# A change to a kernel

A Trainium2 kernel in raw Bass. Each change is traced through the code before it is run; then its result is given, and at the end why.

## The inputs

From the reference program:

~~~python
kernel_name = 'mk_gps_d2_gnn_r8_0a0a13'
~~~

The reference program's inputs, by name, type and shape:

~~~text
x: float32 [1024, 512]
src: int32 [32768]
dst: int32 [32768]
L0_gnn_W: float32 [512, 512]
L0_gnn_b: float32 [512]
L0_gnn_diffusion_weights: float32 [4]
L0_mix_Wq: float32 [512, 512]
L0_mix_Wk: float32 [512, 512]
L0_mix_Wv: float32 [512, 512]
L0_mix_W1: float32 [512, 512]
L0_mix_W2: float32 [512, 512]
L0_ffn_Wg: float32 [512, 8]
L0_ffn_W1: float32 [8, 512, 1024]
L0_ffn_b1: float32 [8, 1024]
L0_ffn_W2: float32 [8, 1024, 512]
L0_ffn_b2: float32 [8, 512]
L1_gnn_W_l: float32 [512, 512]
L1_gnn_W_r: float32 [512, 512]
L1_gnn_att: float32 [8, 64]
L1_gnn_bias: float32 [512]
L1_mix_qkv_weight: float32 [1536, 512]
L1_mix_proj_weight: float32 [512, 512]
L1_mix_proj_bias: float32 [512]
L1_ffn_gamma: float32 [512]
L1_ffn_beta: float32 [512]
L1_ffn_Wd: float32 [64, 128, 512]
L1_ffn_spline_bases: float32 [64, 128, 16]
L1_ffn_spline_slopes: float32 [64, 128, 16]
L1_ffn_Wu: float32 [64, 512, 128]
L1_ffn_scale: float32 [64]
~~~

## The kernel

This version passes the check below. Parts that the changes do not touch are left out, as marked.

~~~python
from contextlib import ExitStack, contextmanager
import concourse.bass as bass
from concourse import mybir
P = 128
N = 1024
D = 512
NT = N // P
KD = D // P
E = 32768
EC = E // P
CH = EC + NT
NG = N // P
NB = CH + NG
EP = NB * P
SEG = 16
BS = NB // SEG
SL = BS * P
# ... lines 18 to 26 left out
AX = mybir.AxisListType
class Chain:
    def __init__(self, eng, sem, base=0):
        self.eng, self.sem, self.base, self.n = eng, sem, base, 0
    def mark(self, ins):
        ins.then_inc(self.sem, 1)
        self.n += 1
        return self.n
    def then(self, ins):
        self.mark(ins)
        self.eng.wait_ge(self.sem, self.base + self.n)
class Mem:
    def __init__(self, nc, ctx, stage):
        self.nc, self.ctx, self.stage = nc, ctx, stage
    def sb(self, name, shape, dt=F32):
        return self.ctx.enter_context(self.nc.sbuf_tensor(f"{self.stage}_{name}", shape, dt))
    def ps(self, name, shape, dt=F32):
        return self.ctx.enter_context(self.nc.psum_tensor(f"{self.stage}_{name}", shape, dt))
    def sem(self, name):
        return self.nc.alloc_semaphore(name=f"{self.stage}_{name}")
# ... lines 47 to 51 left out
def constants(nc, k):
    with ExitStack() as ctx:
        m = Mem(nc, ctx, "const")
        made, laid = m.sem("made"), m.sem("laid")
        row = m.sb("row", [P, N], I32)
        with nc.Block() as block:
            @block.gpsimd
            def _(pool):
# ... lines 60 to 64 left out
                c.then(pool.affine_select(out=k.ident[:, :], in_=k.ident[:, :], compare_op=ALU.not_equal, fill=1.0,
                                          base=0, pattern=[[-1, P]], channel_multiplier=1))
                c.then(pool.affine_select(out=k.before[:, :], in_=k.ones[:, :], compare_op=ALU.is_gt, fill=0.0,
                                          base=0, pattern=[[1, P]], channel_multiplier=-1))
            @block.vector
            def _(dve):
# ... lines 71 to 78 left out
                c.mark(dve.tensor_scalar(k.later[:, :], k.before[:, :], -1.0, 1.0, ALU.mult, ALU.add))
                dve.wait_ge(laid, c.n)
                c.mark(dve.tensor_tensor(k.later[:, :], k.later[:, :], k.ident[:, :], ALU.subtract))
                c.mark(dve.tensor_scalar(k.notbefore_b[:, :], k.before[:, :], 1.0, None, ALU.subtract))
R = 32
TW = R * CH
SLICES = [slice(o, min(o + D, TW)) for o in range(0, TW, D)]
def radix_slots(nc, k, name, digit, slot, groups=None):
    with ExitStack() as ctx:
# ... lines 88 to 94 stand in the diff
        QS = 8
        if groups is not None:
            last, before, total, nblk, shift = (m.sb(x, [P, NG]) for x in ("last", "before", "total", "nblk", "shift"))
            total_i = m.sb("total_i", [P, NG], I32)
        with nc.Block() as block:
            @block.vector
            def _(dve):
                c = Chain(dve, steps)
                for q in range(0, R, QS):
                    shape = [P, QS, CH]
                    dve.tensor_tensor(hot[:, q:q + QS, :], digit[:, :].unsqueeze(1).broadcast_to(shape),
                                      k.iota16[:, q:q + QS].unsqueeze(2).broadcast_to(shape), ALU.is_equal).then_inc(made, 1)
                dve.wait_ge(free, len(SLICES))
                c.then(dve.tensor_tensor_scan(run[:, :], run[:, :], k.ones[:, 0:1].broadcast_to([P, TW]), 0.0, ALU.add, ALU.mult))
                if groups is not None:
# ... lines 110 to 117 left out
                    c.then(dve.tensor_tensor_scan(groups[:, :], nblk[:, :], k.ones[:, 0:NG], 0.0, ALU.add, ALU.mult))
                    c.then(dve.tensor_tensor(shift[:, :], groups[:, :], nblk[:, :], ALU.subtract))
                    c.then(dve.tensor_scalar(shift[:, :], shift[:, :], float(P), None, ALU.mult))
                    c.then(dve.tensor_tensor(shift[:, :], shift[:, :], before[:, :], ALU.subtract))
                    for g in range(NG):
                        c.mark(dve.tensor_scalar(run[:, g * W:(g + 1) * W], run[:, g * W:(g + 1) * W], shift[:, g:g + 1],
                                                 None, ALU.add))
                    dve.wait_ge(steps, c.n)
# ... lines 126 to 141 stand in the diff
                    pe.wait_ge(made, (here.stop - 1) // (QS * CH) + 1)
                    if j >= 4:
                        pe.wait_ge(free, j - 3)
                    pe.matmul(bank[j % 4][:, 0:here.stop - here.start], k.ones_b[:, :], flat(hot)[:, here],
                              start=True, stop=True).then_inc(full, 1)
                pe.wait_ge(free, len(SLICES))
                for j, here in enumerate(SLICES):
# ... lines 149 to 153 left out
            def _(act):
                for j, here in enumerate(SLICES):
                    act.wait_ge(full, j + 1)
                    act.activation(run[:, here], bank[j % 4][:, 0:here.stop - here.start], ACT.Copy).then_inc(free, 1)
def place(nc, k, name, slot, values, outs, width):
    with ExitStack() as ctx:
# ... lines 160 to 171 left out
        zeroed, parted, laid, laid2, far, used, steps = (m.sem(x) for x in (
            "zeroed", "parted", "laid", "laid2", "far", "used", "steps"))
        with nc.Block() as block:
            @block.vector
            def _(dve):
# ... lines 177 to 183 left out
                def lay(n, u):
# ... lines 185 to 188 left out
                    dve.tensor_scalar(blocks[:, u, 0:width], k.iota16[:, 0:width], at_block[:, bass.ds(n, 1)], None,
                                      ALU.is_equal).then_inc(laid, 1)
# ... lines 191 to 199 left out
                dve.wait_ge(used, CH)
# ... lines 201 to 217 left out
            def _(pe):
# ... lines 219 to 221 left out
                with pe.Fori(0, CH // U) as t:
                    for u in range(U):
                        pe.wait_ge(laid, U * t + u + 1)
# ... lines 225 to 230 left out
def sort_edges(nc, k, src, dst, keys_t):
    with ExitStack() as ctx:
        m = Mem(nc, ctx, "sort")
        dst_i = m.sb("dst_i", [P, CH], I32)
        src_i = m.sb("src_i", [P, EC], I32)
        srcf = m.sb("srcf", [P, CH])
        dstf = m.sb("dstf", [P, CH])
        key = m.sb("key", [P, CH])
        digit = m.sb("digit", [P, CH], F16)
        slot = m.sb("slot", [P, CH])
# ... lines 241 to 248 stand in the diff
        with nc.Block() as block:
            @block.sync
            def _(sp):
                sp.dma_start(dst_i[:, 0:EC], dst.rearrange("(p c) -> p c", p=P)).then_inc(loaded, 16)
                sp.dma_start(src_i[:, :], src.rearrange("(p c) -> p c", p=P)).then_inc(loaded, 16)
# ... lines 254 to 266 left out
        radix_slots(nc, k, "low", digit, slot)
        place(nc, k, "placel", slot, (srcf, key), (src2, key2), CH)
        with nc.Block() as block:
            @block.vector
            def _(dve):
                c = Chain(dve, second)
                c.then(dve.tensor_scalar(dst_i[:, :], key2[:, :], -1.0, None, ALU.add))
                c.then(dve.tensor_scalar(dst_i[:, :], dst_i[:, :], SHIFT, None, ALU.arith_shift_right))
# ... lines 275 to 280 stand in the diff
            @block.tensor
            def _(pe):
                for i in range(BS):
                    t = pe.transpose(keyp[:, i * P:(i + 1) * P], k.key[:, i::BS], k.ident[:, :])
                t.then_inc(turned, 1)
            @block.vector
            def _(dve):
# ... lines 288 to 292 left out
                dve.wait_ge(turned, 1)
                dve.tensor_copy(keyrow[:, :], keyp[:, 0:SL]).then_inc(copied, 1)
# ... lines 295 to 302 left out
            def _(sp):
                row = keys_t.rearrange("(a n) -> a n", a=1)
                sp.wait_ge(guarded, 2)
                sp.dma_start(row[:, 0:1], guard[:, 0:1]).then_inc(stored, 16)
                sp.dma_start(row[:, EP + 1:EP + 2], guard[:, 1:2]).then_inc(stored, 16)
                sp.wait_ge(copied, 1)
                sp.dma_start(keys_t[1:EP + 1].rearrange("(s n) -> s n", s=SEG), keyrow[:, :]).then_inc(stored, 16)
                sp.wait_ge(stored, 48)
# ... lines 311 to 315 left out
    k.ident = m.sb("ident", [P, P])
    k.ident_b = m.sb("ident_b", [P, P], BF16)
    k.ones = m.sb("ones", [P, P])
    k.ones_b = m.sb("ones_b", [P, P], BF16)
    k.before = m.sb("before", [P, P])
# ... lines 321 to 336 left out
    _, values = nc.values_load_multi_w_load_instructions(
        k.group_i[0:1, bass.ds(first, count)], engines=[mybir.EngineType.PE], min_val=0, max_val=(NG - 1) * D,
        skip_runtime_bounds_check_because="k.group_i is clamped to the last group where it is made")
    return values
def adjacency(nc, k, adj, rs):
    with ExitStack() as ctx:
# ... lines 343 to 347 left out
        turned, summed, steps = (m.sem(x) for x in ("turned", "summed", "steps"))
        with ExitStack() as inner:
            mi = Mem(nc, inner, "adjc")
            acc = mi.ps("acc", [P, NG * D])
            to = mi.sb("to", [P, NB * P], BF16)
            frm = mi.sb("frm", [P, U, D], BF16)
            with nc.Block() as block:
                @block.vector
                def _(dve):
# ... lines 357 to 363 left out
                    for h in range(2):
                        for u in range(U):
                            if h:
                                dve.wait_ge(used, NB * h)
                            onehots(u, u, h)
                        with dve.Fori(1, NB // U) as t:
                            for u in range(U):
                                dve.wait_ge(used, U * t + (u + 1 - U + NB * h))
                                onehots(U * t + u, u, h)
                        dve.wait_ge(used, NB * (h + 1))
# ... lines 374 to 377 left out
                def _(pe):
                    pe.wait_ge(zeroed, 1)
                    for h in range(2):
                        if h:
                            pe.wait_ge(capped, NG)
# ... lines 383 to 385 left out
                        with pe.Fori(0, NB // U) as t:
                            groups = block_groups(nc, k, U * t, U)
                            for u in range(U):
                                g = groups[u]
                                pe.wait_ge(made, U * t + u + (1 + NB * h))
# ... lines 391 to 395 left out
        with nc.Block() as block:
            @block.tensor
            def _(pe):
                for i in range(NT):
                    if i >= 2:
                        pe.wait_ge(summed, i - 1)
                    for j in range(NT):
                        t = pe.transpose(tp[:, i % 2, j * P:(j + 1) * P], cnt[:, j, i * P:(i + 1) * P], k.ident_b[:, :])
                    t.then_inc(turned, 1)
            @block.vector
            def _(dve):
                c = Chain(dve, steps)
                c.then(dve.tensor_scalar(two[:, :], k.ident[:, :], 2.0, None, ALU.mult))
                for i in range(NT):
                    here = slice(i * P, (i + 1) * P)
                    dve.wait_ge(turned, i + 1)
                    dve.tensor_tensor(both[:, i % 2, :], cnt[:, i, :], tp[:, i % 2, :], ALU.add).then_inc(summed, 1)
                    dve.wait_ge(summed, i + 1)
# ... lines 414 to 419 left out
def products(nc, name, count, produce, evacuate, width=D, dt=F32, ring=4, vector=True, scalar=True, before=None):
    with ExitStack() as ctx:
        m = Mem(nc, ctx, name)
        bank = [m.ps(f"bank{i}", [P, D if dt == F32 else 2 * D], dt) for i in range(ring)]
# ... lines 424 to 426 left out
        with nc.Block() as block:
            @block.tensor
            def _(pe):
                for n in range(count):
                    if n >= ring:
                        done = n - ring + 1
                        pe.wait_ge(free[(n - ring) % 2] if both else free[0], (done + 1) // 2 if both and (n - ring) % 2 == 0
                                   else done // 2 if both else done)
                    produce(pe, n, bank[n % ring]).then_inc(full, 1)
            def drain(eng, which):
                for n in range(count):
                    if not both or n % 2 == which:
                        eng.wait_ge(full, n + 1)
                        evacuate(eng, n, bank[n % ring]).then_inc(free[which if both else 0], 1)
# ... lines 441 to 446 stand in the diff
                def _(act):
                    drain(act, 1)
def copy(eng, out, in_):
    return eng.activation(out, in_, ACT.Copy) if isinstance(eng, bass.BassScalarEngine) else eng.tensor_copy(out, in_)
def accumulate(pe, bank, terms):
    for i, (lhsT, rhs) in enumerate(terms):
        last = pe.matmul(bank, lhsT, rhs, start=(i == 0), stop=(i == len(terms) - 1))
    return last
def turn(nc, k, name, src, dst):
    def produce(pe, n, bank):
        for c in range(KD):
            t = pe.transpose(bank[:, c * P:(c + 1) * P], src[:, n, c * P:(c + 1) * P], k.ident[:, :])
        return t
    products(nc, name, NT, produce, lambda eng, n, bank: copy(
        eng, dst[:, :, n * P:(n + 1) * P], bank[:, :].rearrange("p (c t) -> p c t", c=KD)))
def unturn(nc, k, name, src, dst):
    def produce(pe, n, bank):
        for c in range(KD):
            t = pe.transpose(bank[:, c * P:(c + 1) * P], src[:, c, n * P:(n + 1) * P], k.ident[:, :])
        return t
    products(nc, name, NT, produce, lambda eng, n, bank: copy(eng, dst[:, n, :], bank[:, :]))
def load(nc, name, pairs):
    with ExitStack() as ctx:
        landed = Mem(nc, ctx, name).sem("landed")
        with nc.Block() as block:
            @block.sync
            def _(sp):
# ... lines 474 to 479 stand in the diff
        stats = m.sb("stats", [P, NT, 6])
        mv = m.sb("mv", [P, NT, 2])
        v = m.sb("v", [P, NT])
        r = m.sb("r", [P, NT])
        w = m.sb("w", [P, NT])
        steps, var, root = m.sem("steps"), m.sem("var"), m.sem("root")
        with nc.Block() as block:
# ... lines 487 to 512 left out
            def _(act):
                act.wait_ge(var, 1)
                act.activation(r[:, :], v[:, :], ACT.Sqrt).then_inc(root, 1)
def softmax_rows(nc, name, x, rows, width, scale):
    with ExitStack() as ctx:
        m = Mem(nc, ctx, name)
        top = m.sb("top", [P, rows])
        total = m.sb("total", [P, rows])
        steps, raised, summed = m.sem("steps"), m.sem("raised"), m.sem("summed")
        with nc.Block() as block:
            @block.vector
            def _(dve):
                c = Chain(dve, steps)
                c.then(dve.tensor_reduce(top[:, :], x[:, :, :], AX.X, ALU.max))
                dve.tensor_scalar(top[:, :], top[:, :], -1.0, None, ALU.mult).then_inc(raised, 1)
                for i in range(rows):
                    dve.wait_ge(summed, i + 1)
                    c.then(dve.reciprocal(total[:, i:i + 1], total[:, i:i + 1]))
                    c.mark(dve.tensor_scalar(x[:, i, :], x[:, i, :], total[:, i:i + 1], scale, ALU.mult, ALU.mult))
            @block.scalar
            def _(act):
                act.wait_ge(raised, 1)
                for i in range(rows):
                    act.activation(x[:, i, :], x[:, i, :], ACT.Exp, bias=top[:, i:i + 1],
                                   accum_out=total[:, i:i + 1]).then_inc(summed, 1)
def chunks(w):
# ... lines 539 to 592 stand in the diff
        def halves(out, lhs, rhs, name, extra=None):
            products(nc, name, 2 * KD,
                     lambda pe, n, bank: accumulate(pe, bank[:, :], [
                         (lhs[:, c, (n // 2) * P:(n // 2 + 1) * P], rhs[:, c, (n % 2) * D:(n % 2 + 1) * D]) for c in range(KD)]),
                     lambda eng, n, bank: copy(eng, out[:, n // 2, (n % 2) * D:(n % 2 + 1) * D], bank[:, :])
                     if extra is None else eng.tensor_tensor(
                         out[:, n // 2, (n % 2) * D:(n % 2 + 1) * D], bank[:, :],
                         extra[:, n // 2, (n % 2) * D:(n % 2 + 1) * D], ALU.add), scalar=extra is None)
# ... lines 601 to 606 left out
        turn(nc, k, "mix0_qt", q, qt)
        products(nc, "mix0_c", KD, lambda pe, n, bank: accumulate(pe, bank[:, :], [
            (kk[:, i, n * P:(n + 1) * P], v[:, i, :]) for i in range(NT)]),
                 lambda eng, n, bank: copy(eng, context[:, n, :], bank[:, :]))
        yt, zt = kt, qt
        halves(yt, context, qt, "mix0_a", extra=xt)
        halves(zt, w[:, 3, :, :], yt, "mix0_1")
        products(nc, "mix0_2", NT,
# ... lines 615 to 621 stand in the diff
CT = CAP // P
T = 64
DH = P
GRID = 16
CL = 8
BT = 32
LB = P // BT
NL = (T * BT + N) // P
NBK = NL * LB
W_UP, W_BASE, W_SLOPE, W_SCALE = D, 2 * D, 2 * D + GRID, 2 * D + 2 * GRID
# ... lines 632 to 635 left out
class Signatures:
# ... lines 637 to 646 left out
        self.read, self.steps = m.sem("read"), m.sem("steps")
    def load(self, sp, e, again=True):
        if again:
            sp.wait_ge(self.read, e)
        sp.dma_start(self.w[:, :, :], self.v[:, bass.ds(e * self.G, self.G), 0:D]).then_inc(self.got, 16)
    def reduce(self, dve, e):
        dve.wait_ge(self.got, 16 * e + 16)
        dve.tensor_reduce(self.sums[:, bass.ds(e * (self.G * KD), self.G * KD)],
                          self.w[:, :, :].rearrange("p g (c h) -> p (g c) h", h=DH), AX.X, ALU.add).then_inc(self.read, 1)
# ... lines 656 to 664 left out
def expert_choice(nc, k, a, xt, scores_t, picks, chosen_i, gate):
    with ExitStack() as ctx:
# ... lines 667 to 670 left out
        top = m.sb("top", [P, NT])
        st = m.sb("st", [NE, N])
        sb = m.sb("sb", [P, NE, N])
# ... lines 674 to 688 left out
        loaded, logits, steps, exped, shifted, norm, turned = (m.sem(x) for x in (
            "loaded", "logits", "steps", "exped", "shifted", "norm", "turned"))
        copied, stored, spread, ranked, slots, staged, fetched, out = (m.sem(x) for x in (
            "copied", "stored", "spread", "ranked", "slots", "staged", "fetched", "out"))
        sent = [m.sem(f"sent{i}") for i in range(2)]
        with nc.Block() as block:
            @block.sync
            def _(sp):
                sp.dma_start(wg[:, :, :], chunks(a["L0_ffn_Wg"])).then_inc(loaded, 16)
                sp.wait_ge(copied, 2)
                sp.dma_start(scores_t, st[:, :]).then_inc(stored, 16)
                sp.wait_ge(stored, 16)
                for e in range(NE):
                    sp.dma_start(sb[:, e, :], scores_t[e:e + 1, :].broadcast_to([P, N])).then_inc(spread, 16)
# ... lines 703 to 713 left out
            def _(act):
                act.wait_ge(shifted, 1)
                act.activation(w[:, :, :], s[:, :, :], ACT.Exp).then_inc(exped, 1)
# ... lines 717 to 786 left out
            def _(sp):
                for t in range(CT):
                    sp.dma_start(back[:, :, t, :], picks.rearrange("(e t p) c -> p e t c", e=NE, p=P)[:, :, t, :]).then_inc(fetched, 16)
            @block.vector
            def _(dve):
                dve.wait_ge(fetched, 16 * CT)
                dve.tensor_copy(chosen_i[:, :, :], back[:, :, :, 0]).then_inc(out, 1)
                dve.tensor_copy(gate[:, :, :], back[:, :, :, 1]).then_inc(out, 1)
def experts(nc, k, a, rows, total, chosen_i, gate, sig):
    with ExitStack() as ctx:
# ... lines 797 to 805 left out
        R = 4
# ... lines 807 to 812 left out
        b_in, y_free, turned, laid, hidden, act_done, summed, weighed = (m.sem(x) for x in (
# ... lines 814 to 816 left out
        with nc.Block() as block:
            @block.sync
            def _(sp):
                def weights(e, b):
                    sp.dma_start(w1[:, b, :, :], a["L0_ffn_W1"][bass.ds(e, 1), :, :].rearrange("a (c p) f -> p (a c) f", p=P)).then_inc(w_in[b], 16)
                    sp.dma_start(w2[:, b, :, :], a["L0_ffn_W2"][bass.ds(e, 1), :, :].rearrange("a (c p) f -> p (a c) f", p=P)).then_inc(w_in[b], 16)
                    sp.dma_start(b2[:, b, :], a["L0_ffn_b2"][bass.ds(e, 1), :]).then_inc(w_in[b], 16)
# ... lines 824 to 914 left out
def layer0_ffn(nc, k, a, x1, xn, xt, sig):
    with ExitStack() as ctx:
# ... lines 917 to 920 left out
        total = nc.dram_tensor("expert_total", (N, D), F32).ap()
# ... lines 922 to 932 left out
def gat_gather(pool, tables, indices, idx, bufs, staged, got, free):
# ... lines 934 to 942 left out
    def step(n, i, more=True):
# ... lines 944 to 954 left out
def gat_scores(nc, k, a, xl_t, xr_t, alpha, xt, x2):
    with ExitStack() as ctx:
# ... lines 957 to 961 left out
        loaded, staged, free, steps = (m.sem(x) for x in ("loaded", "staged", "free", "steps"))
        got = [m.sem(f"got{i}") for i in range(RING)]
        mix = Layer1Mix(nc, ctx, k, a, xt, x2)
        with nc.Block() as block:
            @block.sync
            def _(sp):
                sp.dma_start(att[:, :], a["L1_gnn_att"].rearrange("(a h) c -> a (h c)", a=1).broadcast_to([P, D])).then_inc(loaded, 16)
                mix.load(sp)
            @block.gpsimd
            def _(pool):
                mix.constants(pool)
                gat_gather(pool, [xl_t, xr_t], [k.src_i, k.dst_i], idx, [left, right], staged, got, free)
            @block.tensor
            def _(pe):
                mix.multiply(pe)
            @block.scalar
            def _(act):
                mix.evacuate(act)
            @block.vector
            def _(dve):
                dve.sem_inc(free, RING)
                dve.wait_ge(loaded, 16)
                flat = lambda x, b: x[:, b, :, :].rearrange("p u d -> p (u d)")
                def add(b, full):
                    dve.wait_ge(got[b], 16 * 2 * LOT * full)
                    dve.tensor_tensor(flat(left, b), flat(left, b), flat(right, b), ALU.add).then_inc(steps, 1)
# ... lines 988 to 1016 left out
def segment_softmax(nc, k, keys_t, alpha):
    with ExitStack() as ctx:
# ... lines 1019 to 1025 left out
        run = m.sb("run", [P, SL])
# ... lines 1027 to 1032 left out
        bank = [m.ps(f"bank{i}", [P, D]) for i in range(2)]
        rows = m.ps("rows", [1, D])
        col = m.ps("col", [P, D])
        loaded, steps, turned, brought, rowed, summed, colled, shifted, exped = (m.sem(x) for x in (
# ... lines 1037 to 1040 left out
            def _(sp):
                for o in range(3):
                    v = keys_t[o:EP + o].rearrange("(s n) -> s n", s=SEG)
                    for h in range(H8):
                        sp.dma_start(raw[h * SEG:(h + 1) * SEG, o, :], v).then_inc(loaded, 16)
# ... lines 1046 to 1059 left out
            def _(act):
                act.wait_ge(shifted, 1)
                act.activation(al[:, :], al[:, :], ACT.Exp).then_inc(exped, 1)
# ... lines 1063 to 1103 left out
        turned, brought = m.sem("turned_b"), m.sem("brought_b")
        with nc.Block() as block:
            @block.tensor
            def _(pe):
                for i in range(BS):
                    if i >= 2:
                        pe.wait_ge(brought, i - 1)
                    pe.transpose(bank[i % 2][:, 0:P], al[:, i * P:(i + 1) * P], k.ident[:, :]).then_inc(turned, 1)
            @block.vector
            def _(dve):
                for i in range(BS):
                    dve.wait_ge(turned, i + 1)
                    dve.tensor_copy(lanes[:, i, :, :], bank[i % 2][:, 0:P].rearrange("p (h s) -> p h s", h=H8)).then_inc(brought, 1)
def gat_sum(nc, k, a, xl_t, alpha, xn, out):
    with ExitStack() as ctx:
# ... lines 1119 to 1127 left out
        acc = m.ps("acc", [P, NG * D])
        loaded, staged, free, ready, used, zeroed = (m.sem(x) for x in ("loaded", "staged", "free", "ready", "used", "zeroed"))
        steps, low, exped = (m.sem(x) for x in ("steps", "low", "exped"))
# ... lines 1131 to 1133 left out
            def _(sp):
                sp.dma_start(bias[:, :], a["L1_gnn_bias"].rearrange("(a n) -> a n", a=1).broadcast_to([P, D])).then_inc(loaded, 16)
            @block.gpsimd
            def _(pool):
                gat_gather(pool, [xl_t], [k.src_i], idx, [left], staged, got, free)
# ... lines 1139 to 1187 left out
            def _(act):
                for g in range(NG):
                    act.wait_ge(low, g + 1)
                    act.activation(neg[:, g % 2, :], neg[:, g % 2, :], ACT.Exp).then_inc(exped, 1)
# ... lines 1192 to 1210 left out
HD = D // NH
class Ring:
    def __init__(self, m, ring):
        self.bank = [m.ps(f"bank{i}", [P, D]) for i in range(ring)]
        self.full, self.free, self.made, self.brought = m.sem("full"), m.sem("free"), 0, 0
# ... lines 1216 to 1228 left out
class Layer1Mix:
# ... lines 1230 to 1232 left out
        self.k, self.a, self.xt, self.x2 = k, a, xt, x2
# ... lines 1234 to 1242 left out
        self.landed, self.proj_in, self.laid, self.steps, self.divided = (m.sem(x) for x in (
            "landed", "proj_in", "laid", "steps", "divided"))
    def load(self, sp):
        w, a = self.w, self.a
        for i in range(3):
            sp.dma_start(w[:, i, :, :], chunks(a["L1_mix_qkv_weight"])[:, :, i * D:(i + 1) * D]).then_inc(self.landed, 16)
        sp.dma_start(self.bias[:, :], a["L1_mix_proj_bias"].rearrange("(a n) -> a n", a=1)).then_inc(self.landed, 16)
        sp.wait_ge(self.ring.free, 2 * KD)
        sp.dma_start(w[:, 0, :, :], chunks(a["L1_mix_proj_weight"])).then_inc(self.proj_in, 16)
# ... lines 1252 to 1254 left out
    def multiply(self, pe):
        w, xt, qt, kk, v, kv, k, ring = self.w, self.xt, self.qt, self.kk, self.v, self.kv, self.k, self.ring
        def sums(pe, n, bank):
            here = slice(n * P, (n + 1) * P)
# ... lines 1259 to 1263 left out
        def turned(pe, n, bank):
# ... lines 1265 to 1283 left out
    def evacuate(self, act):
        ring, kv, den, pr = self.ring, self.kv, self.den, self.pr
        def heads(act, n, bank):
            for h in range(P // HD):
                here = slice(h * HD, (h + 1) * HD)
# ... lines 1289 to 1315 left out
def route(nc, k, xt, sig, token_t, slot_i, weight_i, token_i):
    with ExitStack() as ctx:
# ... lines 1318 to 1321 left out
        top = m.sb("top", [P, NT])
        best = m.sb("best", [P, NT])
        one = m.sb("one", [P, NT, T])
# ... lines 1325 to 1338 left out
        steps, signed, scored, hot, ranked, zeroed, filled, slotted, sent, back = (m.sem(x) for x in (
            "steps", "signed", "scored", "hot", "ranked", "zeroed", "filled", "slotted", "sent", "back"))
        wide, cwide = [P, NT, T], [P, NT, CL]
        with nc.Block() as block:
            @block.sync
            def _(sp):
                sp.wait_ge(zeroed, 1)
                sp.dma_start(token_t.rearrange("(p l) c -> p (l c)", p=P), zero[:, :]).then_inc(filled, 16)
                sp.wait_ge(sent, 16 * NT)
                sp.dma_start(lot[:, :, :], token_t.rearrange("(l p) c -> p l c", p=P)).then_inc(back, 16)
            @block.gpsimd
            def _(pool):
                pool.wait_ge(filled, 16)
                pool.wait_ge(slotted, 1)
                for i in range(NT):
                    pool.indirect_dma_start(out=token_t, out_offset=bass.IndirectOffsetOnAxis(ap=slot_i[:, i:i + 1], axis=0),
                                            in_=rows[:, i, :], in_offset=None).then_inc(sent, 16)
                pool.wait_ge(sent, 16 * NT)
            @block.tensor
            def _(pe):
# ... lines 1359 to 1363 left out
                pe.wait_ge(hot, 1)
# ... lines 1365 to 1370 left out
            def _(dve):
# ... lines 1372 to 1398 left out
                dve.tensor_copy(oneb[:, :, :], one[:, :, :]).then_inc(hot, 1)
# ... lines 1400 to 1423 left out
def tile_ffn(nc, k, table, rows_t, y_t, weight_i, token_i, room):
    with ExitStack() as ctx:
# ... lines 1426 to 1429 left out
        xt = m.sb("xt", [P, 2, KD, P])
# ... lines 1431 to 1435 left out
        at = m.sb("at", [P, P])
        one = m.sb("one", [P, P, GRID], F16)
        pick = room.rearrange("p c n -> p (c n)").rearrange("p (a b g) -> p a b g", a=2, g=GRID)
        spline = m.sb("spline", [P, 2, P])
        slope = m.sb("slope", [P, P])
        hs = m.sb("hs", [P, 2, P])
        y = m.sb("y", [P, 2, D])
        idx = m.sb("idx", [P, TURN, LB + 1], I32)
# ... lines 1444 to 1453 stand in the diff
                def stage(n, i):
                    pool.tensor_copy(idx[:, i, 0:LB], weight_i[:, bass.ds(LB * n, LB)]).then_inc(staged, 1)
                    pool.tensor_copy(idx[:, i, LB:LB + 1], token_i[:, bass.ds(n, 1)]).then_inc(staged, 1)
                def fetch(i):
                    b = i % R4
                    pool.indirect_dma_start(out=x[:, b, :], out_offset=None, in_=rows_t,
                                            in_offset=bass.IndirectOffsetOnAxis(ap=idx[:, i, LB:LB + 1], axis=0)).then_inc(got[b], 16)
                    for u in range(LB):
                        pool.indirect_dma_start(out=w[:, b, u, :], out_offset=None, in_=table,
                                                in_offset=bass.IndirectOffsetOnAxis(ap=idx[:, i, u:u + 1], axis=0)).then_inc(got[b], 16)
                def step(n, i, more=True):
                    pool.wait_ge(staged, 2 * n + 2)
                    pool.wait_ge(summed, n + 1)
# ... lines 1467 to 1476 left out
            def _(pe):
                pe.sem_inc(hidden, 2)
                pe.sem_inc(summed, R4)
                def down(n, i, got_count):
                    b, r = i % 2, i % R4
                    pe.wait_ge(got[r], got_count)
                    pe.wait_ge(laid, n + 1)
                    for c in range(KD):
                        i = pe.transpose(tb[b][:, c * P:(c + 1) * P], x[:, r, c * P:(c + 1) * P], k.ident[:, :])
                    i.then_inc(turned, 1)
                    pe.wait_ge(laid, n + 3)
                    pe.wait_ge(squashed, n + 1)
                    for u in range(LB):
                        i = accumulate(pe, hb[b][:, u * BT:(u + 1) * BT], [
                            (w[:, r, u, c * P:(c + 1) * P], xt[:, b, c, u * BT:(u + 1) * BT]) for c in range(KD)])
# ... lines 1492 to 1497 stand in the diff
                        i = pe.matmul(yb[b][u * BT:(u + 1) * BT, :], hs[:, b, u * BT:(u + 1) * BT], w[:, r, u, W_UP:W_UP + D],
                                      start=True, stop=True, tile_position=(0, u * BT))
                    i.then_inc(summed, 1)
                lot = 16 * (LB + 1)
# ... lines 1502 to 1513 left out
            def _(act):
                for q in (laid, squashed, scaled, brought):
                    act.sem_inc(q, 2)
                def into(n, i):
                    b = i % 2
                    act.wait_ge(turned, n + 1)
                    act.wait_ge(hidden, n + 1)
                    act.activation(xt[:, b, :, :].rearrange("p c t -> p (c t)"), tb[b][:, :], ACT.Copy).then_inc(laid, 1)
                    act.wait_ge(hidden, n + 3)
                    act.wait_ge(split, n + 1)
                    act.activation(hn[:, i % R4, :], hb[b][:, 0:P], ACT.Sigmoid).then_inc(squashed, 1)
                def out(n, b, r):
                    act.wait_ge(splined, n + 3)
# ... lines 1527 to 1529 left out
                    i.then_inc(scaled, 1)
                    act.wait_ge(summed, n + (R4 + 1))
                    act.wait_ge(y_free, n + 1)
                    act.activation(y[:, b, :], yb[b][:, :], ACT.Copy).then_inc(brought, 1)
# ... lines 1534 to 1542 left out
                        into(n + 2, i + 2)
                    out(n, i % 2, i % R4)
            @block.vector
            def _(dve):
                dve.sem_inc(splined, 2)
# ... lines 1548 to 1554 stand in the diff
                    def three(): return dve.tensor_scalar(r[:, :], r[:, :], 8388608.0, None, ALU.subtract)
                    def four(): return dve.tensor_tensor(above[:, :], r[:, :], s[:, b, :], ALU.is_gt)
                    def five(): return dve.tensor_tensor(cell[:, b, :], r[:, :], above[:, :], ALU.subtract)
                    return one, two, three, four, five
                def lot(n, b, r4, full):
                    base = (A + B) * n + A
                    ahead = cells(1 - b, (r4 + 1) % R4) if full else [None] * A
                    count = [0]
                    def mark(ins):
                        ins.then_inc(steps, 1)
                        count[0] += 1
                        return count[0]
                    def cell_step(j, after):
                        if not full:
                            return 0
                        if j == 0:
                            dve.wait_ge(squashed, n + 4)
                        if after:
                            dve.wait_ge(steps, base + after)
                        return mark(ahead[j]())
                    weights = lambda u, o: w[:, r4, u, o:o + GRID].unsqueeze(1).broadcast_to([P, BT, GRID])
                    hot = mark(dve.tensor_tensor(one[:, :, :], grid, cell[:, b, :].unsqueeze(2).broadcast_to([P, P, GRID]), ALU.is_equal))
                    local = mark(dve.scalar_tensor_tensor(at[:, :], hn[:, r4, :], float(GRID), cell[:, b, :], ALU.mult, ALU.subtract))
# ... lines 1578 to 1597 stand in the diff
                dve.wait_ge(squashed, 3)
                for j, step in enumerate(cells(0, 0)):
                    step().then_inc(steps, 1)
                    dve.wait_ge(steps, j + 1)
                with dve.Fori(0, NL // TURN - 1) as t:
# ... lines 1603 to 1607 left out
            def _(sp):
                sp.sem_inc(y_free, 2)
                v = y_t.rearrange("(l p) d -> p l d", p=P)
                def put(n, b):
                    sp.wait_ge(brought, n + 3)
                    sp.dma_start(v[:, bass.ds(n, 1), :].rearrange("p a d -> p (a d)"), y[:, b, :]).then_inc(stored[b], 16)
                put(0, 0)
                with sp.Fori(0, NL // 2 - 1) as t:
                    put(2 * t + 1, 1)
                    sp.wait_ge(stored[0], 16 * t + 16)
                    sp.sem_inc(y_free, 1)
                    put(2 * t + 2, 0)
                    sp.wait_ge(stored[1], 16 * t + 16)
                    sp.sem_inc(y_free, 1)
# ... lines 1622 to 1624 left out
def layer1_ffn(nc, k, a, x3, xn, xt, sig, out):
    with ExitStack() as ctx:
# ... lines 1627 to 1645 left out
        got, summed, stored = m.sem("got"), m.sem("summed"), m.sem("stored")
        y = xn
        with nc.Block() as block:
            @block.gpsimd
            def _(pool):
                for i in range(NT):
                    pool.indirect_dma_start(out=y[:, i, :], out_offset=None, in_=y_t,
                                            in_offset=bass.IndirectOffsetOnAxis(ap=slot_i[:, i:i + 1], axis=0)).then_inc(got, 16)
            @block.vector
            def _(dve):
                dve.tensor_tensor(xa[:, :, :], xa[:, :, :], x3[:, :, :], ALU.add).then_inc(summed, 1)
                dve.wait_ge(got, 16 * NT)
                dve.wait_ge(summed, 1)
                dve.tensor_tensor(xa[:, :, :], xa[:, :, :], y[:, :, :], ALU.add).then_inc(summed, 1)
            @block.sync
            def _(sp):
                sp.wait_ge(summed, 2)
                sp.dma_start(chunks(out), xa[:, :, :]).then_inc(stored, 16)
                sp.wait_ge(stored, 16)
# ... lines 1665 to 1670 left out
def program(nc, a, out):
    with ExitStack() as ctx:
        k = keep(nc, ctx)
        m = Mem(nc, ctx, "x")
        x, xn, xt, x1 = (m.sb(s, [P, NT, D]) for s in ("x", "xn", "xt", "x1"))
        xt = xt[:, :, :].rearrange("p a b -> p (a b)").rearrange("p (c n) -> p c n", c=KD)
        sig = m.sb("sig", [P, KD, T + CL], BF16)
# ... lines 1678 to 1689 stand in the diff
            turn(nc, k, "turn2", xn, xt)
            layer1_gnn(nc, k, a, keys_t, xn, xt, x1)
        with part(nc):
            layer1_ffn(nc, k, a, x1, xn, xt, sig, out)
def lay_out(name, v):
# ... lines 1695 to 1720 left out
~~~

## The check

Each version is built for the chip and then run in the instruction-level simulator with its race detector on. The run must end, and the outputs must be finite and agree with the reference within bounds. A version can fail by a data race, a semaphore race, a deadlock, NaN or inf, wrong values, a read of memory that it has not written, or a refusal by the build. The simulator fills memory that was never written with NaN and refuses most reads of bytes that still belong to an earlier tile.

## Change 1, to the kernel above

~~~diff
--- before.py
+++ after.py
@@ -88,7 +88,6 @@
         m = Mem(nc, ctx, name)
         hot = m.sb("hot", [P, R, CH], BF16)
         run = m.sb("run", [P, TW])
-        prod = m.sb("prod", [P, R, CH])
         bank = [m.ps(f"bank{i}", [P, D]) for i in range(4)]
         made, full, free, full2, free2, steps = (m.sem(x) for x in ("made", "full", "free", "full2", "free2", "steps"))
         flat = lambda x: x[:, :, :].rearrange("p q n -> p (q n)")
@@ -126,16 +125,16 @@
                 def masked(j):
                     here = SLICES[j]
                     dve.wait_ge(free2, j + 1)
-                    c.mark(dve.tensor_tensor(flat(prod)[:, here], flat(prod)[:, here], flat(hot)[:, here], ALU.mult))
+                    c.mark(dve.tensor_tensor(run[:, here], run[:, here], flat(hot)[:, here], ALU.mult))
                 for j, here in enumerate(SLICES):
                     dve.wait_ge(full2, j + 1)
-                    dve.tensor_tensor(flat(prod)[:, here], bank[j % 4][:, 0:here.stop - here.start], run[:, here],
+                    dve.tensor_tensor(run[:, here], bank[j % 4][:, 0:here.stop - here.start], run[:, here],
                                       ALU.add).then_inc(free2, 1)
                     if j:
                         masked(j - 1)
                 masked(len(SLICES) - 1)
                 dve.wait_ge(steps, c.n)
-                c.then(dve.tensor_reduce(slot[:, :], prod[:, :, :].rearrange("p q n -> p n q"), AX.X, ALU.add))
+                c.then(dve.tensor_reduce(slot[:, :], run[:, :].rearrange("p (q n) -> p n q", n=CH), AX.X, ALU.add))
             @block.tensor
             def _(pe):
                 for j, here in enumerate(SLICES):
@@ -241,8 +240,6 @@
         src2 = m.sb("src2", [P, CH])
         key2 = m.sb("key2", [P, CH])
         gend = m.sb("gend", [P, NG])
-        ging = m.sb("ging", [P, NB, NG])
-        keyrow = m.sb("keyrow", [SEG, SL])
         guard = m.sb("guard", [1, 2])
         loaded, first, second, third = (m.sem(x) for x in ("loaded", "first", "second", "third"))
         SHIFT = R.bit_length() - 1
@@ -275,6 +272,8 @@
                 c.then(dve.tensor_copy(digit[:, :], dst_i[:, :]))
         radix_slots(nc, k, "high", digit, slot, groups=gend)
         place(nc, k, "placeh", slot, (src2, key2), (k.srcf, k.key), NB)
+        ging = m.sb("ging", [P, NB, NG])
+        keyrow = m.sb("keyrow", [SEG, SL])
         keyp = m.ps("keyp", [SEG, 5 * D])
         turned, copied, stored, guarded = (m.sem(x) for x in ("turned", "copied", "stored", "guarded"))
         with nc.Block() as block:
@@ -441,6 +440,8 @@
             if vector:
                 @block.vector
                 def _(dve):
+                    if before is not None:
+                        before(dve)
                     drain(dve, 0)
             if scalar:
                 @block.scalar
@@ -474,6 +475,19 @@
                 for out, in_ in pairs:
                     sp.dma_start(out, in_).then_inc(landed, 16)
                 sp.wait_ge(landed, 16 * len(pairs))
+def fetch_ahead(nc, name, pairs):
+    landed = nc.alloc_semaphore(name=f"{name}_landed")
+    with nc.Block() as block:
+        @block.sync
+        def _(sp):
+            for out, in_ in pairs:
+                sp.dma_start(out, in_).then_inc(landed, 16)
+    return landed, 16 * len(pairs)
+def fetched(nc, ahead):
+    with nc.Block() as block:
+        @block.sync
+        def _(sp):
+            sp.wait_ge(*ahead)
 def layernorm(nc, k, name, x, out, extra=None):
     with ExitStack() as ctx:
         m = Mem(nc, ctx, name)
@@ -539,54 +553,59 @@
     return w.rearrange("(c p) n -> p c n", p=P)
 def tile_terms(lhsT, rhs, n, kd=KD):
     return [(lhsT[:, c, n * P:(n + 1) * P], rhs[:, c, :]) for c in range(kd)]
-def layer0_gnn(nc, k, a, x, xn, xt, sum_out):
+def layer0_gnn(nc, k, a, x, xn, xt, x1):
     with ExitStack() as ctx:
         m = Mem(nc, ctx, "gnn0")
         adj = m.sb("adj", [P, NT, N])
         rs = m.sb("rs", [P, NT])
+        w, b = xn[:, 0:KD, :], xn[0:1, KD, :]
+        dw = m.sb("dw", [P, 4])
+        weights = fetch_ahead(nc, "gnn0_w", [
+            (w[:, :, :], chunks(a["L0_gnn_W"])), (b, a["L0_gnn_b"].rearrange("(a n) -> a n", a=1)),
+            (dw[:, :], a["L0_gnn_diffusion_weights"].rearrange("(a n) -> a n", a=1).broadcast_to([P, 4]))])
         adjacency(nc, k, adj, rs)
-        w = m.sb("w", [P, KD, D])
-        b = m.sb("b", [1, D])
-        dw = m.sb("dw", [P, 4])
         cur = [m.sb(f"cur{i}", [P, NT, D]) for i in range(2)]
         acc = m.sb("acc", [P, NT, D])
-        load(nc, "gnn0_load", [(w[:, :, :], chunks(a["L0_gnn_W"])), (b[:, :], a["L0_gnn_b"].rearrange("(a n) -> a n", a=1)),
-                               (dw[:, :], a["L0_gnn_diffusion_weights"].rearrange("(a n) -> a n", a=1).broadcast_to([P, 4]))])
+        fetched(nc, weights)
         products(nc, "gnn0_h", NT,
-                 lambda pe, n, bank: accumulate(pe, bank[:, :], tile_terms(xt, w, n) + [(k.ones[0:1, :], b[:, :])]),
+                 lambda pe, n, bank: accumulate(pe, bank[:, :], tile_terms(xt, w, n) + [(k.ones[0:1, :], b)]),
                  lambda eng, n, bank: copy(eng, cur[0][:, n, :], bank[:, :]))
-        mixed, summed = m.sem("mixed"), m.sem("summed")
+        summed = m.sem("summed")
+        flat = lambda z: z[:, :, :].rearrange("p t d -> p (t d)")
+        def first_terms(dve):
+            dve.tensor_scalar(flat(acc), flat(cur[0]), dw[:, 0:1], None, ALU.mult).then_inc(summed, 1)
+        def term(step, src):
+            def add(dve):
+                dve.wait_ge(summed, step)
+                dve.scalar_tensor_tensor(flat(acc), flat(src), dw[:, step:step + 1], flat(acc), ALU.mult, ALU.add).then_inc(summed, 1)
+            return add
+        before = first_terms
         for step in range(3):
             src, dst = cur[step % 2], cur[(step + 1) % 2]
             products(nc, f"gnn0_s{step}", NT,
                      lambda pe, n, bank: accumulate(pe, bank[:, :], tile_terms(adj, src, n, NT)),
                      lambda eng, n, bank: eng.activation(dst[:, n, :], bank[:, :], ACT.Copy, scale=rs[:, n:n + 1])
                      if isinstance(eng, bass.BassScalarEngine)
-                     else eng.tensor_scalar(dst[:, n, :], bank[:, :], rs[:, n:n + 1], None, ALU.mult))
-            with nc.Block() as block:
-                @block.vector
-                def _(dve):
-                    flat = lambda z: z[:, :, :].rearrange("p t d -> p (t d)")
-                    if step == 0:
-                        dve.tensor_scalar(flat(acc), flat(src), dw[:, 0:1], None, ALU.mult).then_inc(summed, 1)
-                        dve.wait_ge(summed, 1)
-                    dve.scalar_tensor_tensor(flat(acc), flat(dst), dw[:, step + 1:step + 2], flat(acc), ALU.mult,
-                                             ALU.add).then_inc(summed, 1)
-                    if step == 2:
-                        dve.wait_ge(summed, 4)
-                        dve.scalar_tensor_tensor(flat(sum_out), flat(acc), 0.0, flat(x), ALU.max, ALU.add).then_inc(summed, 1)
-def layer0_mix(nc, k, a, xn, xt, x1):
+                     else eng.tensor_scalar(dst[:, n, :], bank[:, :], rs[:, n:n + 1], None, ALU.mult), before=before)
+            before = term(step + 1, dst)
+        with nc.Block() as block:
+            @block.vector
+            def _(dve):
+                before(dve)
+                dve.wait_ge(summed, 4)
+                dve.scalar_tensor_tensor(flat(acc), flat(acc), 0.0, flat(x), ALU.max, ALU.add).then_inc(summed, 1)
+                dve.wait_ge(summed, 5)
+                dve.tensor_tensor(flat(x1), flat(x1), flat(acc), ALU.add).then_inc(summed, 1)
+def layer0_mix(nc, k, xn, xt, x1, w, ahead):
     with ExitStack() as ctx:
         m = Mem(nc, ctx, "mix0")
-        w = m.sb("w", [P, 5, KD, D])
         q = m.sb("q", [P, NT, D])
         qt = m.sb("qt", [P, KD, N])
         kt = m.sb("kt", [P, KD, N])
         kk = m.sb("kk", [P, NT, D])
         v = m.sb("v", [P, NT, D])
         context = q[:, 0:KD, :]
-        names = ("Wq", "Wk", "Wv", "W1", "W2")
-        load(nc, "mix0_load", [(w[:, i, :, :], chunks(a[f"L0_mix_{s}"])) for i, s in enumerate(names)])
+        fetched(nc, ahead)
         wk = w[:, 1, :, :]
         products(nc, "mix0_q", NT, lambda pe, n, bank: accumulate(pe, bank[:, :], tile_terms(xt, w[:, 0, :, :], n)),
                  lambda eng, n, bank: copy(eng, q[:, n, :], bank[:, :]))
@@ -615,7 +634,7 @@
                  lambda pe, n, bank: (accumulate(pe, bank[:, :], tile_terms(zt, w[:, 4, :, :], n)), [
                      pe.matmul(bank[:, c * P:(c + 1) * P], yt[:, c, n * P:(n + 1) * P], k.ident[:, :], start=False,
                                stop=(c == KD - 1), skip_group_check=True) for c in range(KD)][-1])[1],
-                 lambda eng, n, bank: eng.tensor_tensor(x1[:, n, :], bank[:, :], x1[:, n, :], ALU.add), scalar=False)
+                 lambda eng, n, bank: copy(eng, x1[:, n, :], bank[:, :]))
 NE = 8
 CAP = 256
 FF = 1024
@@ -1444,10 +1463,12 @@
         tb = [m.ps(f"tb{i}", [P, D]) for i in range(2)]
         hb = [m.ps(f"hb{i}", [P, D]) for i in range(2)]
         yb = [m.ps(f"yb{i}", [P, D]) for i in range(2)]
+        gb = [m.ps(f"gb{i}", [P, D]) for i in range(2)]
         got = [m.sem(f"got{i}") for i in range(R4)]
         stored = [m.sem(f"stored{i}") for i in range(2)]
-        staged, turned, laid, hidden, squashed, splined, summed, brought, y_free, steps, split, scaled = (m.sem(x) for x in (
-            "staged", "turned", "laid", "hidden", "squashed", "splined", "summed", "brought", "y_free", "steps", "split", "scaled"))
+        staged, turned, laid, hidden, squashed, splined, summed, brought, y_free, steps, split, scaled, sloped, gathered = (m.sem(x) for x in (
+            "staged", "turned", "laid", "hidden", "squashed", "splined", "summed", "brought", "y_free", "steps", "split", "scaled",
+            "sloped", "gathered"))
         with nc.Block() as block:
             @block.gpsimd
             def _(pool):
@@ -1492,6 +1513,9 @@
                     i.then_inc(hidden, 1)
                 def up(n, i):
                     b, r = i % 2, i % R4
+                    pe.wait_ge(sloped, n + 1)
+                    pe.wait_ge(split, n + 3)
+                    accumulate(pe, gb[b][:, 0:P], [(k.ident[:, :], pick[:, 1, :, g]) for g in range(GRID)]).then_inc(gathered, 1)
                     pe.wait_ge(scaled, n + 3)
                     pe.wait_ge(brought, n + 1)
                     for u in range(LB):
@@ -1548,7 +1572,7 @@
                 dve.sem_inc(split, R4)
                 grid = k.iota16[:, 0:GRID].unsqueeze(1).broadcast_to([P, P, GRID])
                 blk = lambda z, u: z[:, u * BT:(u + 1) * BT]
-                A, B = 5, 2 * LB + 4
+                A, B = 5, 2 * LB + 2
                 def cells(b, r4):
                     def one(): return dve.tensor_scalar(s[:, b, :], hn[:, r4, :], float(GRID), BELOW, ALU.mult, ALU.min)
                     def two(): return dve.tensor_scalar(r[:, :], s[:, b, :], 8388608.0, None, ALU.add)
@@ -1578,20 +1602,23 @@
                     c1 = cell_step(0, 0)
                     dve.wait_ge(steps, base + hot)
                     for u in range(LB):
-                        picked_s = mark(dve.tensor_tensor(blk(pick[:, 1], u), blk(one, u), weights(u, W_SLOPE), ALU.mult))
+                        i = dve.tensor_tensor(blk(pick[:, 1], u), blk(one, u), weights(u, W_SLOPE), ALU.mult)
+                        if u < LB - 1:
+                            mark(i)
+                        else:
+                            i.then_inc(sloped, 1)
                     c2 = cell_step(1, c1)
                     for u in range(LB):
                         picked_b = mark(dve.tensor_tensor(blk(pick[:, 0], u), blk(one, u), weights(u, W_BASE), ALU.mult))
                     c3 = cell_step(2, c2)
-                    dve.wait_ge(steps, base + picked_s)
-                    slope_in = mark(dve.tensor_reduce(slope[:, :], pick[:, 1], AX.X, ALU.add))
                     c4 = cell_step(3, c3)
                     dve.wait_ge(steps, base + picked_b)
                     dve.wait_ge(scaled, n + 1)
                     base_in = mark(dve.tensor_reduce(spline[:, b, :], pick[:, 0], AX.X, ALU.add))
                     cell_step(4, c4)
-                    dve.wait_ge(steps, base + slope_in)
-                    dve.tensor_tensor(slope[:, :], slope[:, :], at[:, :], ALU.mult).then_inc(split, 1)
+                    dve.wait_ge(steps, base + base_in)
+                    dve.wait_ge(gathered, n + 1)
+                    dve.tensor_tensor(slope[:, :], gb[b][:, 0:P], at[:, :], ALU.mult).then_inc(split, 1)
                     dve.wait_ge(split, n + (R4 + 1))
                     dve.tensor_tensor(spline[:, b, :], spline[:, b, :], slope[:, :], ALU.add).then_inc(splined, 1)
                     assert count[0] == (A if full else 0) + B, count
@@ -1678,12 +1705,17 @@
         keys_t = nc.dram_tensor("edge_keys", (EP + 2,), F32).ap()
         with part(nc):
             constants(nc, k)
-            sort_edges(nc, k, a["src"], a["dst"], keys_t)
-            load(nc, "loadx", [(x[:, :, :], chunks(a["x"]))])
-            layernorm(nc, k, "ln0", x, xn)
-            turn(nc, k, "turn0", xn, xt)
+            tokens = fetch_ahead(nc, "x", [(x[:, :, :], chunks(a["x"]))])
+            with ExitStack() as mixing:
+                w = Mem(nc, mixing, "mix0").sb("w", [P, 5, KD, D])
+                weights = fetch_ahead(nc, "mix0_w", [(w[:, i, :, :], chunks(a[f"L0_mix_{s}"]))
+                                                     for i, s in enumerate(("Wq", "Wk", "Wv", "W1", "W2"))])
+                sort_edges(nc, k, a["src"], a["dst"], keys_t)
+                fetched(nc, tokens)
+                layernorm(nc, k, "ln0", x, xn)
+                turn(nc, k, "turn0", xn, xt)
+                layer0_mix(nc, k, xn, xt, x1, w, weights)
             layer0_gnn(nc, k, a, x, xn, xt, x1)
-            layer0_mix(nc, k, a, xn, xt, x1)
         with part(nc):
             layer0_ffn(nc, k, a, x1, xn, xt, sig)
             layernorm(nc, k, "ln2", x1, xn)
~~~

### Trace

1. Hunks in order.
- `radix_slots`: `prod` is dropped; add and mask work in place on `run`, and the reduce reads it.
- `sort_edges`: `ging`, `keyrow` are allocated after the second `place`.
- `products`: `before(dve)` runs ahead of `drain(dve, 0)`.
- New `fetch_ahead` and `fetched`: the DMA is issued in one block and awaited in a later one.
- `layer0_gnn`: `w`, `b` become views of `xn`; the diffusion terms move into `before`; the result is added to `x1`; semaphore `summed`.
- `layer0_mix`: `w` is passed in; `mix0_2` copies into `x1`.
- `tile_ffn`: PSUM `gb`, semaphores `sloped`, `gathered`; the slope reduce moves to TensorE; `B = 2 * LB + 2`.
- `program`: prefetch of `x` and five weights; the mix runs before the gnn.

2. `run` in place. The add on slice j follows the scan (`c.then`) and, with groups, `dve.wait_ge(steps, c.n)`. `masked(j)` waits `free2 >= j + 1`, which the add of slice j raises. Slices are disjoint. CH = 264, TW = 8448, and `"p (q n) -> p n q"` with `n=CH` gives [128, 264, 32], the view the old reduce had. The reduce follows `dve.wait_ge(steps, c.n)`. ScalarE's writes of `run` end at `free >= len(SLICES)`. Nothing is left unordered here.

3. SBUF during the sort. The new `w` takes 5·4·512·4 = 40,960 bytes; `prod` frees 8448·4 = 33,792, `ging` 272·8·4 = 8,704, `keyrow` 17·128·4 = 8,704. The peak inside `radix_slots` falls by 10,240. Inside `place` it rises by 23,552; its allocations are left out. In the mix, `w` only moves; in the gnn the total shrinks by `w` and `b`.

4. Prefetch into `w`. It is a fresh allocation after `constants`, possibly over `row`. Does SyncE wait for the `constants` block to end? Blocks in this kernel hand data on with no semaphore, as `adjacency`'s second block reads `cnt` straight away, so the code rests on the block boundary for compute order. The sort's `sp` DMAs use `loaded` and `stored`, separate semaphores. `fetched(nc, ahead)` waits for 80 = 5·16, and `fetched(nc, tokens)` for 16, before the readers' blocks. `w` stays allocated while its DMA is in flight.

5. Prefetch into `xn`. The last printed readers are `turn0`'s transposes, blocks earlier. The mix's printed body lines do not name `xn`. `xn[:, 0:4, :]` has the shape of the old `w`; `b = xn[0:1, 4, :]` is [1, 512] on partition 0, disjoint from it. The wait is 48 = 3·16. `dw` is allocated before `adjacency` and is not overlapped by its scratch. `xt` must survive the mix: `yt, zt = kt, qt`, and `xt` is only read, as in `mix0_q` and as `extra`.

6. Diffusion terms. Step 0: `first_terms` writes `acc` from `cur[0]`, summed = 1; TensorE reads `cur[0]` too, and the drains write `cur[1]`. Step 1: `term(1, cur[1])` waits 1, raises to 2, with `src = cur[1]` only read. Step 2: `term(2, cur[0])` waits 2, raises to 3, with `src = cur[0]`. The drains of step 2 overwrite `cur[1]`, read by term 1 a block earlier. Last block: `term(3, cur[1])` waits 3, gives 4; wait 4, relu plus `x`, 5; wait 5, add into `x1`, which `mix0_2` wrote whole. The sum equals the old one.

7. PSUM space in `tile_ffn`: `tb`, `hb`, `yb`, `gb` are 2 tiles each of 2 KiB, 8 banks, exactly the number the Trainium skill ("PSUM — Partial Sum Buffer") gives. Further allocations, if any, are in left-out lines.

8. Mark count. LB = 4, so B = 10: `hot`, `local`, 3 slope marks, 4 base marks, `base_in` make 10, plus A = 5 cell steps. `base = 15n + 5` matches the 5 prologue steps. The assert holds. Order of marks in a lot: hot 1, local 2, c1 3, slopes 4–6, c2 7, bases 8–11, c3 12, c4 13, base_in 14, last cell 15.

9. The gather. `pick[:, 1, :, g]` is [128, 128] with step 16; an identity on the left and 16 accumulated matmuls give the sum over g, `start` on the first only. TensorE waits `sloped >= n + 1`, raised by the fourth slope product. The first three raise only `steps`; VectorE's queue is strict FIFO according to the same PSUM page, and the passing code waited likewise on the last product alone, then on the same engine. The dtype of `room` comes from left-out lines; the old f32 reduce and the views of `xn`-like tiles point to fp32, matching `k.ident`.

10. Reuse of `gb[b]`. `split` starts at R4; `R4 = 4` is consistent with `n + 2` look-ahead, its definition is left out. After lot m, split = 4 + m + 1. `pe.wait_ge(split, n + 3)` needs m = n − 2, the previous reader of the same bank: n = 0 needs 3, n = 1 needs 4 (both met at once), n = 2 needs 5 (lot 0 done). VectorE reads `gb[b]` after `gathered >= n + 1`. The bank is never shared in time.

11. Overwrite of `pick[:, 1]` by lot n+1 while TensorE reads lot n's. VectorE waits `gathered >= n + 1` in lot n, and the slope products of lot n+1 come later in program order. The increment sits on the last matmul, and matmuls complete in order per the Trainium skill ("TensorE: Matmul & The Clock Gate"). That wait closes it.

12. The removed waits. `slope_in` covered `at` (mark 2); `base + base_in` (14) covers it now, and also orders the final add after `base_in`. `one` is rewritten by `hot` of lot n+1: its readers are the first three slope products and the base products, awaited at `picked_b` (11), and the fourth slope product, whose completion reaches VectorE through `sloped` → matmul → `gathered`. The weights `w[:, r4]` are refilled after `summed`, raised in `up` after `sloped` and `scaled`. `slope` was last read by the final add of lot n−1, which raises `splined`; 14 later VectorE completions are awaited before the rewrite, as 12 were before.

13. Deadlock? `up(n)` now needs lot n's slope products. Before them VectorE needs `squashed >= n + 4`, which is `into(n + 1)` (start value 2), which needs `down(n + 1)`. The old `up(n)` already waited `scaled >= n + 3`, behind `splined` of lot n and so behind the same `squashed`, so `down(n + 1)` already precedes `up(n)`. Between `sloped` and the `gathered` wait, lot n needs `scaled >= n + 1`, from `out(n − 2)`'s first part. ScalarE runs `into(n + 2)` before `out(n)`; it needs `down(n + 2)` and `split >= n + 3`. If TensorE issues `down(n + 2)` before `up(n)`, `down(n + 2)` waits `laid >= n + 5` (that same `into`'s first copy) and `squashed >= n + 3`; none depends on lot n. If after, the old code would have hung, since `up(n)` needs `out(n)`. No cycle forms. The TensorE loop lines are left out.

14. Weighing. No printed line shows a fault. Open items are the space inside `place`, any unseen PSUM allocation beyond 8 banks, and the dtype of `room`. The riskiest new access is TensorE's read of `pick[:, 1]` against VectorE's rewrite, closed by `pe.wait_ge(sloped, n + 1)` and `dve.wait_ge(gathered, n + 1)`. The forecast is a pass.

Verdict before the run: it passes the check (chance of passing: 72 in 100).

### Result

The version passed the check.

## Why change 1 passed

A near version was refused by the build:

~~~text
AssertionError: ran out of SBUF while allocating tensor low_prod (dt.float32[128, 32, 264]); need 33792B, have 29152B (base=200192, top=229344)
  line 1715, in program: sort_edges(nc, k, a["src"], a["dst"], keys_t)
  line 265, in sort_edges: radix_slots(nc, k, "low", digit, slot)
  line 91, in radix_slots: prod = m.sb("prod", [P, R, CH])
  line 42, in sb: return self.ctx.enter_context(self.nc.sbuf_tensor(f"{self.stage}_{name}", shape, dt))
~~~

From that version to this one (the hunks that bear on the fault; 2 others are left out):

~~~diff
--- before.py
+++ after.py
@@ -89,5 +89,4 @@
         hot = m.sb("hot", [P, R, CH], BF16)
         run = m.sb("run", [P, TW])
-        prod = m.sb("prod", [P, R, CH])
         bank = [m.ps(f"bank{i}", [P, D]) for i in range(4)]
         made, full, free, full2, free2, steps = (m.sem(x) for x in ("made", "full", "free", "full2", "free2", "steps"))
@@ -127,8 +126,8 @@
                     here = SLICES[j]
                     dve.wait_ge(free2, j + 1)
-                    c.mark(dve.tensor_tensor(flat(prod)[:, here], flat(prod)[:, here], flat(hot)[:, here], ALU.mult))
+                    c.mark(dve.tensor_tensor(run[:, here], run[:, here], flat(hot)[:, here], ALU.mult))
                 for j, here in enumerate(SLICES):
                     dve.wait_ge(full2, j + 1)
-                    dve.tensor_tensor(flat(prod)[:, here], bank[j % 4][:, 0:here.stop - here.start], run[:, here],
+                    dve.tensor_tensor(run[:, here], bank[j % 4][:, 0:here.stop - here.start], run[:, here],
                                       ALU.add).then_inc(free2, 1)
                     if j:
@@ -136,5 +135,5 @@
                 masked(len(SLICES) - 1)
                 dve.wait_ge(steps, c.n)
-                c.then(dve.tensor_reduce(slot[:, :], prod[:, :, :].rearrange("p q n -> p n q"), AX.X, ALU.add))
+                c.then(dve.tensor_reduce(slot[:, :], run[:, :].rearrange("p (q n) -> p n q", n=CH), AX.X, ALU.add))
             @block.tensor
             def _(pe):
~~~

In the near version, SBUF space ran out during the sort. The change allocates `w` ([P, 5, KD, D], 40,960 bytes per partition) before `sort_edges`, so it is live through `radix_slots`.

The deciding rule comes from the message: live `sbuf_tensor` allocations must fit under top=229344. With `w`, `hot` and `run` placed, the base stood at 200192, leaving 29,152 bytes. `prod = m.sb("prod", [P, R, CH])` needs 32·264·4 = 33,792, which is 4,640 too many.

This version drops that line and works in place on `run`, so the 29,152 bytes stay free. The "high" call adds six [P, NG] tiles of 32 bytes.

The same `prod` line stood in the earlier passing kernel, where `w` was allocated only in `layer0_mix`. By calculation (not run), its peak in the "low" call was 200,192 − 40,960 + 17,408 (`ging`, `keyrow`) + 33,792 = 210,432.

The in-place form is ordered by the code. The add on slice j follows the awaited scan. `masked(j)` has `dve.wait_ge(free2, j + 1)`. The reduce follows `dve.wait_ge(steps, c.n)` and reads the view `"p (q n) -> p n q"`. The simulator pass settles nothing about the chip.

The trace in hindsight. The forecast was right. Steps 3 and 2 decided it: the 10,240-byte fall in `radix_slots` recounts, and the in-place waits hold. Step 14 named `pick[:, 1]` as riskiest; the near version failed on space instead.

Step 12 is false in "as 12 were before". The old rewrite of `slope` was the reduce, behind `base + picked_s` (mark 7) and `cell_step(2, c2)`'s wait (mark 8), so 8.

Steps 3 (`place`), 5 (the mix's use of `xn`), 7, 9 (dtype of `room`), 10 (`R4 = 4`) and 13 rested on left-out lines; step 4 inferred block-boundary order. The build and run settle the space in `place`, the eight banks and the operand dtype, for the checker.

To carry over. When a prefetch moves an allocation ahead of an earlier stage, add its bytes to that stage's peak and subtract what the change frees there. Where a scratch buffer is dropped for in-place work, check the wait before each rewrite.
